# A change to a kernel

A Trainium2 kernel in raw Bass. Each change is traced through the code before it is run; then its result is given, and at the end why.

## The inputs

The reference program's inputs, by name, type and shape:

~~~text
x: float32 [32, 32, 512]
cond_128: float32 [32, 128]
fside_S_0: float32 [32]
L0_cond_weight: float32 [32, 8, 9]
L0_cond_c_weight: float32 [32, 128]
L0_ffn_router_w: float32 [512, 16]
L0_ffn_router_b: float32 [16]
L0_ffn_router_bias: float32 [16]
L0_ffn_ew1: float32 [16, 512, 128]
L0_ffn_eb1: float32 [16, 128]
L0_ffn_ew2: float32 [16, 512, 128]
L0_ffn_eb2: float32 [16, 128]
L0_ffn_ew3: float32 [16, 128, 512]
L0_ffn_eb3: float32 [16, 512]
L0_ffn_sw1: float32 [512, 256]
L0_ffn_sb1: float32 [256]
L0_ffn_sw2: float32 [512, 256]
L0_ffn_sb2: float32 [256]
L0_ffn_sw3: float32 [256, 512]
L0_ffn_sb3: float32 [512]
L1_cond_W0: float32 [128, 128]
L1_cond_b0: float32 [128]
L1_cond_W1: float32 [128, 128]
L1_cond_b1: float32 [128]
L1_cond_W2: float32 [128, 8]
L1_cond_b2: float32 [8]
L1_cond_weight: float32 [8, 32, 32, 1]
L1_cond_bias_k: float32 [8, 32]
L1_ffn_qweight: int32 [8, 512, 16]
L1_ffn_lut4: float32 [512, 16]
L1_ffn_lut8: float32 [512, 256]
L1_ffn_bias: float32 [512]
~~~

## The kernel

This version passes the check below. Parts that the changes do not touch are left out, as marked.

~~~python
from contextlib import ExitStack
import numpy as np
import concourse.bass as bass
from concourse import mybir
F32 = mybir.dt.float32
BF16 = mybir.dt.bfloat16
F32R = mybir.dt.float32r
I32 = mybir.dt.int32
U8 = mybir.dt.uint8
F8 = mybir.dt.float8e4
ALU = mybir.AluOpType
ACT = mybir.ActivationFunctionType
X = mybir.AxisListType.X
P = 128
N, C, L = 32, 32, 512
T = N * C
TT = T // P
NT = P // C
TAPS, GROUPS = 9, 4
S = 4
NB = L // S
D = 128
E, INTER, TOPK = 16, 128, 2
EG = 4
MC = 2
KE = 8
KT = KE * C // P
ET = TOPK * T // P + E - 1
TILE_LOOPS = (ET - 1) // 4 - 1
O = 512
OI = P // 8
QT = O // OI
G8 = 8
NG = O // G8
BITS_LOOP = (QT - 1) // TILE_LOOPS
BITS_FIRST = QT - BITS_LOOP * TILE_LOOPS
PARTS = 3
HALVES = 2
BLOCK = P // G8
NBLOCK = NG // BLOCK
LT = L // P
BIG = 3.0e38
EST_SQ = 64.0 ** 2 + 2.0 ** -11
SMALL = [("cT", N), ("cwT", C), ("W0", D), ("W1", D), ("W2", KE), ("b0", 1), ("b1", 1), ("sb1", MC), ("sb2", MC),
         ("wk", KT * C), ("rw", S * E), ("convb", C), ("b2", KE), ("bk", C), ("rb", E), ("rbias", E)]
CONST = [("ident", P), ("iota", P), ("rev", E), ("thr", TT), ("tri", E * E), ("blk", NT), ("dmask", C), ("pidx", 1),
         ("tbase", TT), ("ksel", KT * P), ("upper", P), ("mhi", 2 * P), ("mlo", 2 * P), ("mbias", 1), ("ones8", G8)]
def spans(table):
    at, out = 0, {}
    for name, width in table:
        out[name] = slice(at, at + width)
        at += width
    return out, at
SM, SMALL_W = spans(SMALL)
CO, CONST_W = spans(CONST)
def bc(ap, axis, n):
    u = ap.unsqueeze(axis)
    shape = list(u.shape)
    shape[axis] = n
    return u.to_broadcast(shape)
class Region:
    def __init__(self, flat, at=0):
        self.flat, self.at = flat, at
    def __call__(self, shape, dt=F32):
        size = int(np.prod(shape[1:]))
        words = size * mybir.dt.size(dt) // 4
        ap = self.flat[0:shape[0], self.at:self.at + words]
        self.at += words
        assert self.at <= self.flat.shape[1]
        if dt != self.flat.dtype:
            ap = ap.bitcast(dt)
        names = " ".join(f"d{i}" for i in range(len(shape) - 1))
        return ap.rearrange(f"p ({names}) -> p {names}", **{f"d{i}": n for i, n in enumerate(shape[1:])})
def build(nc, A):
    with ExitStack() as ctx:
        def sb(name, shape, dt=F32):
            return ctx.enter_context(nc.sbuf_tensor(name, shape, dt))
        def sem(name):
            return ctx.enter_context(nc.semaphore(name))
        psum = ctx.enter_context(nc.psum_tensor("psum", [P, 8, 512], F32))
        bank = [psum[:, i] for i in range(8)]
        xc_rows = nc.dram_tensor("xc_rows", (T, L), F32, kind="Internal").ap()
        y_slots = nc.dram_tensor("y_slots", (ET * P, L), F32, kind="Internal").ap()
# ... lines 84 to 111 left out
        sw12 = sb("sw12", [P, S, 4 * INTER])
        sw3 = sb("sw3", [P, MC, L])
        b3x = sb("b3x", [E + 1, L])
        hs = sb("hs", [P, MC, T])
        al = [a.rearrange("p (n i) -> p n i", n=N) for a in (ctxrep[:], bd[:].rearrange("p t k -> p (t k)"))]
        after_conv = Region(x4[:].rearrange("p n b -> p (n b)"))
        score = sb("score", [P, TT, E])
        ra = sb("ra", [P, TT, E])
# ... lines 120 to 138 left out
        slot_i = sb("slot_i", [P, TOPK, TT], I32)
        sq_i = sb("sq_i", [P, TOPK, TT], I32)
        sr_i = sb("sr_i", [P, TOPK, TT], I32)
        sq_f = sb("sq_f", [P, TOPK, TT])
        sr_f = sb("sr_f", [P, TOPK, TT])
        silu_s = after_conv([P, 2, 512])
        onehot_r = after_conv([P, TOPK, TT, P], BF16)
        onehot_q = after_conv([P, TOPK, TT, 32])
        tok_p = after_conv([P, TOPK, TT, 32], BF16)
        tok_t = after_conv([P, TOPK, TT, 32], BF16)
        tok_of_slot = sb("tok_of_slot", [P, 32], I32)
        eidw = after_conv([P, 32, E])
        eid_f = sb("eid_f", [P, 32])
        expert_of_tile = sb("expert_of_tile", [P, 32], I32)
        after_shared = Region(xcT[:].rearrange("p j t -> p (j t)"))
        spare = Region(hs[:].rearrange("p m t -> p (m t)"))
        yg = [spare([P, L]) for _ in range(4)]
        xg = [after_shared([P, L]) for _ in range(2)] + yg[2:]
        xgT = [after_shared([P, S, P]) for _ in range(2)]
        h12 = [after_shared([P, 2 * INTER]) for _ in range(2)]
        sil = [after_shared([P, INTER]) for _ in range(2)]
        hid = [after_shared([P, INTER]) for _ in range(2)]
        hidT = [after_shared([INTER, P]) for _ in range(2)]
        b12rep = [after_shared([P, 2 * INTER]) for _ in range(2)]
        y_sb = [xc_stage[:, i] for i in range(2)]
        after_al = Region(ctxrep[:])
        qw = after_al([P, QT, L // 32], I32)
        lut4 = after_al([P, NG, G8])
        bits = Region(x4[:].rearrange("p n b -> p (n b)"))([P, QT, L], U8)
        lut4_parts = Region(diag[:].rearrange("p n c -> p (n c)"))([P, NG, PARTS, G8], BF16)
        match = Region(wconv[:].rearrange("p d m -> p (d m)"))([P, 2, 2, P], BF16)
        rounded_words = HALVES * (2 * L + 2 * LT * P + 2 * LT * O) + 2 * P
        rounded_early = Region(nc.alloc_sbuf_tensor_at("rounded_early", [P, HALVES * 2 * 2 * P + 2 * L], F32R,
                                                       offset=sw12_at)[:])
        lut8 = [Region(sw3[:].rearrange("p m l -> p (m l)"), 2 * P * i)([P, 2, P]) for i in range(2)]
        lut8_halves = [rounded_early([P, HALVES, 2, P]) for _ in range(2)]
        hot_hi = [rounded_early([P, L]) for _ in range(2)]
        rounded = Region(nc.alloc_sbuf_tensor_at("rounded", [P, rounded_words], F32R, offset=w12_at)[:])
        place = rounded([P, 2 * P - G8], F32R)
        after_up = Region(w12[:].rearrange("p e j m -> p (e j m)"), rounded_words)
        hot_lo = [after_up([P, L], BF16) for _ in range(4)]
        prod = [rounded([P, HALVES, L], F32R) for _ in range(2)]
        wTh = rounded([P, HALVES, LT, O], F32R)
        wTl = rounded([P, HALVES, LT, O], F32R)
        after_down = Region(w3[:].rearrange("p e l -> p (e l)"))
        xb = after_down([P, TT, L])
        ybias = after_down([P, L])
        w_rows = after_down([P, NBLOCK, L])
        aT_halves = [rounded([P, HALVES, LT, P], F32R) for _ in range(2)]
        sq = [after_down([P, LT, P]) for _ in range(2)]
        sq_sum = [after_down([P, P]) for _ in range(2)]
        high = [after_down([P, 1], I32) for _ in range(2)]
        after_tiles = Region(xcT[:].rearrange("p j t -> p (j t)"))
        wTl_sum = after_tiles([P, LT, O])
        aT = [after_tiles([P, LT, P]) for _ in range(2)]
        ysel = [after_tiles([P, L]) for _ in range(2)]
        s_small = sem("small_loaded")
        s_const = sem("const_loaded")
        s_x4 = [sem(f"x4_loaded{i}") for i in range(4)]
        s_wconv = sem("wconv_loaded")
        s_xrows = sem("x_rows_loaded")
        s_shared = sem("shared_weights_loaded")
        s_b3 = sem("b3_loaded")
        s_w = sem("expert_weights_loaded")
        s_ones = sem("ones_ready")
        s_masks = sem("masks_ready")
        s_ctx = sem("ctx_summed")
# ... lines 206 to 238 left out
        s_gT = sem("gateT_ready")
        s_sup = sem("shared_up_summed")
        s_silu = sem("shared_silu_ready")
        s_hs = sem("shared_hidden_ready")
        s_z = sem("shared_out_summed")
        s_zadd = sem("shared_out_added")
        s_gather = [sem(f"rows_gathered{i}") for i in range(4)]
        s_xTp = sem("rows_turned")
        s_xTe = sem("rows_turned_copied")
        s_b12 = [sem(f"expert_bias_loaded{i}") for i in range(2)]
        s_up = sem("expert_up_summed")
        s_hb = sem("expert_bias_added")
        s_hsilu = sem("expert_silu_ready")
        s_hg = sem("expert_hidden_ready")
        s_hTp = sem("expert_hidden_turned")
        s_hTe = sem("expert_hidden_turned_copied")
        s_down = sem("expert_down_summed")
        s_ye = sem("expert_out_copied")
        s_yw = [sem(f"expert_out_written{i}") for i in range(2)]
        s_back = [sem(f"out_rows_gathered{i}") for i in range(4)]
        s_comb = sem("out_rows_added")
        s_q = sem("packed_bits_loaded")
        s_l4 = sem("lut4_loaded")
        s_l4p = sem("lut4_split")
        s_match = sem("match_weights_ready")
        s_bits = sem("bit_chunks_ready")
        s_lut8 = [sem(f"lut8_loaded{i}") for i in range(2)]
        s_l8hi = sem("table_rounded")
        s_l8 = sem("table_halves_ready")
        s_place = sem("placing_ones_ready")
        s_mh = sem("high_nibbles_matched")
        s_ml = sem("low_nibbles_matched")
        s_hi = sem("high_onehot_ready")
        s_lo = sem("low_onehot_ready")
        s_G = sem("table_rows_summed")
        s_prod = sem("values_chosen")
        s_wblock = sem("weight_rows_summed")
        s_wrows = sem("weight_rows_bank_free")
        s_wl = sem("low_weights_summed")
        s_wlfree = sem("low_weights_bank_free")
        s_wTp = sem("weights_turned")
        s_whi = sem("weights_rounded")
        s_wlo = sem("weight_rests_ready")
        s_aThi = sem("linear_input_rounded")
        s_aTlo = sem("linear_input_rest_ready")
        s_ybias = sem("ybias_loaded")
        s_pool = sem("pool_chain")
        s_xb = sem("residual_bias_ready")
        s_amm = sem("linear_input_summed")
        s_aT = sem("linear_input_ready")
        s_sq = sem("squares_ready")
        s_sqsum = sem("squares_added")
        s_norm = sem("norms_summed")
        s_high = sem("precision_chosen")
        s_ymm = sem("linear_summed")
        s_ylc = sem("low_result_copied")
        s_ysel = sem("result_chosen")
        s_yout = sem("result_ready")
        s_out = [sem(f"result_written{i}") for i in range(2)]
        s_v = sem("vector_chain")
        s_a = sem("scalar_chain")
        def over_tiles(eng, step, last):
            for i in range(4):
                step(0, i)
            with eng.Fori(1, 1 + TILE_LOOPS) as u:
                for i in range(4):
                    step(u, i)
            for k in range(4 * (1 + TILE_LOOPS), last + 1):
                step(k // 4, k % 4)
        block = ctx.enter_context(nc.Block())
        @block.sync
        def _(sp):
            sp.dma_start(small[:], A["small"]).then_inc(s_small, 16)
            sp.dma_start(wconv[:], A["wconv"]).then_inc(s_wconv, 16)
            for i in range(4):
                sp.dma_start(x4[:, 8 * i:8 * i + 8, :], A["x4"][:, 8 * i:8 * i + 8, :]).then_inc(s_x4[i], 16)
            sp.dma_start(sw12[:], A["sw12"]).then_inc(s_shared, 16)
            sp.dma_start(sw3[:], A["sw3"]).then_inc(s_shared, 16)
            sp.dma_start(b3x[:], A["b3x"]).then_inc(s_b3, 16)
            sp.dma_start(x_rows[:], A["x_rows"]).then_inc(s_xrows, 16)
            for e in range(0, E, 2):
                sp.wait_ge(s_stage, e // 2 + 1)
                sp.dma_start(w12[:, e:e + 2], A["w12"][:, e:e + 2]).then_inc(s_w, 16)
                sp.dma_start(w3[:, e:e + 2], A["w3"][:, e:e + 2]).then_inc(s_w, 16)
                if e == 8:
                    sp.wait_ge(s_agg, 1)
                    sp.dma_start(qw, A["q"]).then_inc(s_q, 16)
                    sp.dma_start(lut4, A["lut4"]).then_inc(s_l4, 16)
            sp.wait_ge(s_route, 1)
            sp.wait_ge(s_sup, 2 * MC)
            def step(u, i):
                k, kk, par = 4 * u + i, 2 * u + i // 2, i % 2
                if not isinstance(k, int) or k < ET:
                    if not isinstance(k, int) or k >= 2:
                        sp.wait_ge(s_hb, k - 1)
                    e = sp.value_load(expert_of_tile[0:1, bass.ds(k, 1)], min_val=0, max_val=E - 1)
                    sp.dma_start(b12rep[par], A["b12"][bass.ds(e, 1), :].partition_broadcast(P)).then_inc(s_b12[par], 16)
                if not isinstance(k, int) or k >= 2:
                    sp.wait_ge(s_ye, k - 1)
                    sp.dma_start(y_slots[bass.ds((k - 2) * P, P), :], y_sb[par]).then_inc(s_yw[par], 16)
            over_tiles(sp, step, ET + 1)
            def tables(u, par):
                t = 2 * u + par
                sp.wait_ge(s_l8, t - 1)
                sp.dma_start(lut8[par], A["lut8"][bass.ds(t, 1)].rearrange("a p g m -> p (a g) m")).then_inc(s_lut8[par], 16)
            sp.wait_ge(s_down, ET)
            sp.dma_start(ybias, A["ybias"].partition_broadcast(P)).then_inc(s_ybias, 16)
            with sp.Fori(1, QT // 2) as u:
                tables(u, 0)
                tables(u, 1)
            for t in range(TT):
                sp.wait_ge(s_yout, t + 1)
                sp.dma_start(A["out"][P * t:P * t + P, :], ysel[t % 2]).then_inc(s_out[t % 2], 16)
            for i in range(2):
                sp.wait_ge(s_out[i], 16 * TT // 2)
        @block.gpsimd
        def _(pool):
            nc.gpsimd.memset(ones[:], 1.0).then_inc(s_ones, 1)
            nc.gpsimd.memset(ones_bf[:], 1.0).then_inc(s_ones, 1)
            nc.gpsimd.memset(gate17[:], 1.0).then_inc(s_ones, 1)
            pool.wait_ge(s_const, 16)
            nc.gpsimd.tensor_copy(upper_bf[:], co["upper"]).then_inc(s_masks, 1)
            pool.wait_ge(s_route, 2)
            pool.wait_ge(s_sup, 2 * MC)
            for i in range(2):
                pool.wait_ge(s_xcw[i], 16 * TT // 2)
            for k in range(ET):
                if k == 2:
                    pool.wait_ge(s_z, TT)
                if k >= 4:
                    pool.wait_ge(s_xTp, k - 3)
                nc.gpsimd.indirect_dma_start(xg[k % 4], None, xc_rows,
                                             bass.IndirectOffsetOnAxis(tok_of_slot[:, k:k + 1], 0)).then_inc(s_gather[k % 4], 16)
            pool.wait_ge(s_yw[0], 16 * ((ET + 1) // 2))
            pool.wait_ge(s_yw[1], 16 * (ET // 2))
            pool.wait_ge(s_down, ET)
            pool.wait_ge(s_zadd, TT)
            pool.wait_ge(s_ybias, 16)
            chain = 0
            def gather_back(n):
                t, c = n // TOPK, n % TOPK
                nc.gpsimd.indirect_dma_start(yg[n % 4], None, y_slots,
                                             bass.IndirectOffsetOnAxis(slot_i[:, c, t:t + 1], 0)).then_inc(s_back[n % 4], 16)
            for n in range(4):
                gather_back(n)
# ... lines 384 to 399 left out
        def _(act):
# ... lines 401 to 409 left out
            def stage_rows(t):
                act.wait_ge(s_turn, t + 1)
                if t >= 2:
                    act.wait_ge(s_xcw[t % 2], 16 * (t // 2))
                nc.scalar.activation(xc_stage[:, t % 2], bank[2 + t % 2], ACT.Copy).then_inc(s_stage, 1)
                act.wait_ge(s_stage, t + 1)
                act.dma_start(xc_rows[P * t:P * t + P, :], xc_stage[:, t % 2]).then_inc(s_xcw[t % 2], 16)
# ... lines 417 to 426 left out
            def shared_silu(n):
                act.wait_ge(s_sup, n + 1)
                if n >= 2:
                    act.wait_ge(s_hs, n - 1)
                nc.scalar.activation(silu_s[:, n % 2], bank[2 * (n % 2)], ACT.Silu,
                                     bias=sm["sb1"][:, n % MC:n % MC + 1]).then_inc(s_silu, 1)
# ... lines 433 to 442 left out
            def turned_rows(kk, par):
                k = 2 * kk + par
                act.wait_ge(s_xTp, k + 1)
                if not isinstance(k, int) or k >= 2:
                    act.wait_ge(s_up, k - 1)
                nc.scalar.activation(xgT[par].rearrange("p j t -> p (j t)"), bank[par], ACT.Copy).then_inc(s_xTe, 1)
            def step(u, i):
                k, kk, par = 4 * u + i, 2 * u + i // 2, i % 2
                if not isinstance(k, int) or k + 1 < ET:
                    turned_rows(kk + par, 1 - par)
                if not isinstance(k, int) or k >= 2:
                    act.wait_ge(s_down, k - 1)
                    if not isinstance(k, int) or k >= 4:
                        act.wait_ge(s_yw[par], 16 * (kk - 1))
                    nc.scalar.activation(y_sb[par], bank[5 + par], ACT.Copy).then_inc(s_ye, 1)
                if not isinstance(k, int) or k < ET:
                    act.wait_ge(s_hb, k + 1)
                    if not isinstance(k, int) or k >= 2:
                        act.wait_ge(s_hg, k - 1)
                    nc.scalar.activation(sil[par], h12[par][:, 0:INTER], ACT.Silu).then_inc(s_hsilu, 1)
            act.wait_ge(s_z, TT)
            for t in range(2):
                act.dma_start(lut8[t], A["lut8"][t].rearrange("p g m -> p g m")).then_inc(s_lut8[t], 16)
            turned_rows(0, 0)
            over_tiles(act, step, ET + 1)
            def round_table(u, par):
                act.wait_ge(s_lut8[par], 16 * (u + 1))
                nc.scalar.activation(lut8_halves[par][:, 0], lut8[par], ACT.Copy).then_inc(s_l8hi, 1)
            def step(r, i):
                g = BLOCK * r + i
                act.wait_ge(s_mh, g + 1)
                nc.scalar.activation(hot_hi[i % 2], bank[0], ACT.Relu, bias=co["mbias"]).then_inc(s_hi, 1)
                act.wait_ge(s_ml, g + 1)
                nc.scalar.activation(hot_lo[i % 4], bank[1], ACT.Relu, bias=co["mbias"]).then_inc(s_lo, 1)
                if i % 2 == 0 and (not isinstance(g, int) or 2 <= g < NG - 2):
                    round_table(BLOCK // 4 * r + (i // 2 + 1) // 2, (i // 2 + 1) % 2)
            def copy_rows(r):
                act.wait_ge(s_wblock, r + 1)
                nc.scalar.activation(w_rows[:, bass.ds(r, 1)].rearrange("p a l -> p (a l)"), bank[6],
                                     ACT.Copy).then_inc(s_wrows, 1)
            act.wait_ge(s_up, ET)
            round_table(0, 0)
            round_table(0, 1)
            step(0, 0)
            step(0, 1)
            with act.Fori(0, NBLOCK - 1) as r:
                for i in range(2, BLOCK + 2):
                    step(r, i)
                copy_rows(r)
            for i in range(2, BLOCK):
                step(NBLOCK - 1, i)
            act.wait_ge(s_wlfree, QT + 1)
            nc.scalar.activation(wTl[:, 0], wTl_sum, ACT.Copy).then_inc(s_whi, 1)
# ... lines 496 to 499 left out
            def round_input(t):
                act.wait_ge(s_aT, t + 1)
                if t >= 2:
                    act.wait_ge(s_ymm, 2 * t - 2)
                nc.scalar.activation(aT_halves[t % 2][:, 0], aT[t % 2], ACT.Copy).then_inc(s_aThi, 1)
# ... lines 505 to 520 left out
        def _(dve):
            chain = [0]
            def link(ins):
                chain[0] += 1
                ins.then_inc(s_v, 1)
                dve.wait_ge(s_v, chain[0])
# ... lines 527 to 532 left out
            def conv_out(t):
                dve.wait_ge(s_conv, t + 1)
                if t == 0:
                    dve.wait_ge(s_ctxrep, 2)
                cr = ctxrep[:, P * t:P * t + P].rearrange("p (n c) -> p n c", n=NT)
                v.tensor_tensor(
                    xcT[:, :, P * t:P * t + P].rearrange("p j (n c) -> p n j c", n=NT),
                    bank[t % 2].rearrange("p (n j c) -> p n j c", n=NT, j=S),
                    bc(cr, 2, S), ALU.add).then_inc(s_xcT, 1)
# ... lines 542 to 551 left out
            v.tensor_scalar(att[:], att[:], attw[:, KE + 2:KE + 3], None, ALU.mult).then_inc(s_att, 1)
            v.tensor_copy(match[:, 0].rearrange("p a m -> p (a m)"), co["mhi"]).then_inc(s_match, 1)
            v.tensor_copy(match[:, 1].rearrange("p a m -> p (a m)"), co["mlo"]).then_inc(s_match, 1)
            dve.wait_ge(s_logit, 1)
            link(v.tensor_tensor(score[:], bank[4][:, 0:TT * E].rearrange("p (t e) -> p t e", t=TT),
# ... lines 557 to 570 left out
            def first_max(out, m, n, a, b):
                link(v.tensor_reduce(r1[:], m, X, ALU.max))
                link(v.tensor_tensor(a, m, bc(r1[:], 2, n), ALU.is_equal))
                link(v.tensor_tensor(b, a, bc(co["rev"][:, 0:n], 1, TT), ALU.mult))
                link(v.tensor_reduce(r2[:], b, X, ALU.max))
                link(v.tensor_tensor(out, b, bc(r2[:], 2, n), ALU.is_equal))
# ... lines 577 to 599 left out
            def shared_hidden(n):
                half, m = n // MC, n % MC
                dve.wait_ge(s_silu, n + 1)
                v.scalar_tensor_tensor(hs[:, m, 512 * half:512 * half + 512], bank[2 * (n % 2) + 1],
                                       sm["sb2"][:, m:m + 1], silu_s[:, n % 2], ALU.add, ALU.mult).then_inc(s_hs, 1)
# ... lines 605 to 635 left out
            def make_bit(t, tiles, n):
                move = (6 - n % 8, ALU.logical_shift_left) if n % 8 < 7 else (1, ALU.logical_shift_right)
                packed_bytes = qw[:, bass.ds(t, tiles)].rearrange("p t w -> p (t w)").bitcast(U8)
                packed_bytes = packed_bytes.rearrange("p (w b) -> p w b", b=4)
                out = bits[:, bass.ds(t, tiles)].rearrange("p t (w s) -> p (t w) s", s=32)
                ins = v.tensor_scalar(out[:, :, n], packed_bytes[:, :, n // 8], move[0], 0x40, move[1], ALU.bitwise_and)
                if n == 31:
                    ins.then_inc(s_bits, 1)
            def split_lut4(k):
                ins = v.tensor_copy(lut4_parts[:, :, k], lut4)
                if k == PARTS - 1:
                    ins.then_inc(s_l4p, 1)
                else:
                    link(ins)
                    link(v.tensor_tensor(lut4, lut4, lut4_parts[:, :, k], ALU.subtract))
            dve.wait_ge(s_xrows, 16)
            for t in range(TT):
# ... lines 653 to 657 left out
                v.tensor_tensor(x_rows[:, t], x_rows[:, t], bank[t % 4], ALU.add).then_inc(s_zadd, 1)
            def step(u, i):
                k, kk, par = 4 * u + i, 2 * u + i // 2, i % 2
                if not isinstance(k, int) or k >= 1:
                    dve.wait_ge(s_hTp, k)
                    if not isinstance(k, int) or k >= 3:
                        dve.wait_ge(s_down, k - 2)
                    v.tensor_copy(hidT[1 - par], bank[4][:, 0:P]).then_inc(s_hTe, 1)
                if not isinstance(k, int):
                    for n in range(8 * i, 8 * i + 8):
                        make_bit(BITS_LOOP * u + BITS_FIRST - BITS_LOOP, BITS_LOOP, n)
                elif 1 <= k <= PARTS:
                    dve.wait_ge(s_l4, 16)
                    split_lut4(k - 1)
                if not isinstance(k, int) or k < ET:
                    dve.wait_ge(s_up, k + 1)
                    dve.wait_ge(s_b12[par], 16 * (kk + 1))
                    if not isinstance(k, int) or k >= 2:
                        dve.wait_ge(s_hg, k - 1)
                    v.tensor_tensor(h12[par], bank[2 + par][:, 0:2 * INTER], b12rep[par], ALU.add).then_inc(s_hb, 1)
                    dve.wait_ge(s_hsilu, k + 1)
                    v.tensor_tensor(hid[par], sil[par], h12[par][:, INTER:2 * INTER], ALU.mult).then_inc(s_hg, 1)
            over_tiles(dve, step, ET)
            link(v.tensor_scalar(place, co["pidx"].to_broadcast([P, 2 * P - G8]), 0.0, None, ALU.mult))
            v.tensor_copy(place[:, P - G8:P], co["ones8"]).then_inc(s_place, 1)
            def split_table(t, par):
                dve.wait_ge(s_l8hi, t + 1)
                v.tensor_tensor(lut8_halves[par][:, 1], lut8[par], lut8_halves[par][:, 0].bitcast(F32),
                                ALU.subtract).then_inc(s_l8, 1)
            def copy_weights(t):
                dve.wait_ge(s_wl, t + 1)
                v.tensor_reduce(wTl_sum[:, :, bass.ds(OI * t, OI)].rearrange("p i (g c) -> p i g c", g=2),
                                bank[7][:, 0:LT * 2 * PARTS * G8].rearrange("p (i g k c) -> p i g c k", g=2, k=PARTS, c=G8),
                                X, ALU.add).then_inc(s_wlfree, 1)
            def step(r, i):
                g = BLOCK * r + i
                t = BLOCK // 2 * r + i // 2
                dve.wait_ge(s_G, g + 1)
                dve.wait_ge(s_lo, g + 1)
                v.tensor_tensor(prod[i % 2], bc(hot_lo[i % 4], 1, HALVES), psum[:, 2 + 2 * (i % 2):4 + 2 * (i % 2)],
                                ALU.mult).then_inc(s_prod, 1)
                if i % 2 == 1 and (not isinstance(g, int) or t + 2 < QT):
                    split_table(t + 2, i // 2 % 2)
                if i % 2 == 0 and (not isinstance(g, int) or g >= 1):
                    copy_weights(t - 1)
            v.memset(r1[:], 0.0).then_inc(s_wrows, 1)
            v.memset(r2[:], 0.0).then_inc(s_wlfree, 1)
            split_table(0, 0)
            split_table(1, 1)
            step(0, 0)
            with dve.Fori(0, NBLOCK - 1) as r:
                for i in range(1, BLOCK + 1):
                    step(r, i)
            for i in range(1, BLOCK):
                step(NBLOCK - 1, i)
            copy_weights(QT - 1)
            dve.wait_ge(s_whi, 1)
# ... lines 715 to 719 left out
            def linear_in(t):
                dve.wait_ge(s_amm, t + 1)
                if t >= 2:
                    dve.wait_ge(s_aTlo, t - 1)
                    dve.wait_ge(s_sq, t - 1)
                v.tensor_tensor(aT[t % 2], bank[t % 2].rearrange("p (j k) -> p j k", j=LT),
                                bc(aggbrep[:, P * t:P * t + P], 1, LT), ALU.add).then_inc(s_aT, 1)
                dve.wait_ge(s_aThi, t + 1)
                v.tensor_tensor(aT_halves[t % 2][:, 1], aT[t % 2], aT_halves[t % 2][:, 0].bitcast(F32),
                                ALU.subtract).then_inc(s_aTlo, 1)
            def add_squares(t):
                dve.wait_ge(s_sq, t + 1)
                if t >= 2:
                    dve.wait_ge(s_norm, t - 1)
                v.tensor_reduce(sq_sum[t % 2], sq[t % 2].rearrange("p j t -> p t j"), X, ALU.add).then_inc(s_sqsum, 1)
# ... lines 735 to 750 left out
        def _(pe):
            mm = nc.tensor.matmul
            pe.wait_ge(s_small, 16)
            mm(bank[5][0:N, 0:C], sm["cT"], sm["cwT"], start=True, stop=True).then_inc(s_ctx, 1)
            mm(bank[6][:, 0:N], sm["W0"], sm["cT"], start=True, stop=True).then_inc(s_h1, 1)
            pe.wait_ge(s_h1T, 1)
            mm(bank[6][:, 0:N], sm["W1"], h1T[:], start=True, stop=True).then_inc(s_h2, 1)
            pe.wait_ge(s_ones, 3)
            pe.wait_ge(s_diag, 1)
            for h in range(2):
                mm(bank[4 + 3 * h], ones[0:N, :], diag[0:N, 16 * h:16 * h + 16, :].rearrange("p n c -> p (n c)"),
                   start=True, stop=True).then_inc(s_ctxrep_mm, 1)
            pe.wait_ge(s_wconv, 16)
            def conv(t):
                pe.wait_ge(s_x4[t // 2], 16)
                if t >= 2:
                    pe.wait_ge(s_xcT, t - 1)
                for k in range(NT):
                    for d in range(3):
                        last = mm(bank[t % 2][:, P * k:P * k + P], x4[:, NT * t + k, d:d + NB], wconv[:, d],
                                  start=(d == 0), stop=(d == 2))
                last.then_inc(s_conv, 1)
            def turn(t):
# ... lines 774 to 782 left out
                for j in range(S):
                    last = mm(bank[4][:, E * t:E * t + E], xcT[:, j, P * t:P * t + P], sm["rw"][:, E * j:E * j + E],
                              start=(j == 0), stop=(j == S - 1))
                if t == TT - 1:
                    last.then_inc(s_logit, 1)
            for t in range(TT):
# ... lines 789 to 791 left out
                if t == 3:
                    pe.wait_ge(s_h2T, 1)
                    mm(bank[5][0:N, 0:KE], h2T[:], sm["W2"], start=True, stop=True).then_inc(s_attl, 1)
            turn(TT - 1)
            def shared_up(n):
# ... lines 797 to 803 left out
                for w in range(2):
                    for j in range(S):
                        last = mm(bank[2 * (n % 2) + w], sw12[:, j, 256 * w + P * m:256 * w + P * m + P],
                                  xcT[:, j, 512 * half:512 * half + 512], start=(j == 0), stop=(j == S - 1))
                last.then_inc(s_sup, 1)
            def shared_down(t):
                pe.wait_ge(s_hs, 2 if t < 4 else 4)
                if t < 4:
                    pe.wait_ge(s_gT, 2)
                else:
                    pe.wait_ge(s_zadd, t - 3)
                for m in range(MC):
                    mm(bank[t % 4], hs[:, m, P * t:P * t + P], sw3[:, m], start=(m == 0), stop=False)
                mm(bank[t % 4], gateT[:, P * t:P * t + P], b3x[:], start=False, stop=True).then_inc(s_z, 1)
            shared_up(0)
            pe.wait_ge(s_att, 1)
            nc.tensor.transpose(bank[6][0:KE, 0:N], att[:], ident[0:N, 0:N]).then_inc(s_attTp, 1)
            pe.wait_ge(s_attT, 1)
            for k in range(KT):
                mm(bank[5][:, N * k:N * k + N], co["ksel"][0:KE, P * k:P * k + P], attT[:], start=True, stop=True)
            last = mm(bank[6][0:N, 0:C], attT[:], sm["bk"][0:KE], start=True, stop=True)
            last.then_inc(s_attrep, 2)
            shared_up(1)
            pe.wait_ge(s_al, 3)
            for t in range(TT):
                for k in range(KT):
                    last = mm(bank[5][:, C * t:C * t + C], al[k][:, NT * t:NT * t + NT, :].rearrange("p n i -> p (n i)"),
                              sm["wk"][:, C * k:C * k + C], start=(k == 0), stop=(k == KT - 1))
            last.then_inc(s_agg, 1)
            for h in range(2):
                mm(bank[6 + h], ones[0:N, :], diag[0:N, 16 * h:16 * h + 16, :].rearrange("p n c -> p (n c)"),
                   start=True, stop=True).then_inc(s_agg, 1)
            pe.wait_ge(s_sel, 1)
            pe.wait_ge(s_masks, 1)
            pe.wait_ge(s_aggbrep, 2)
            sel = sel_bf[:].rearrange("p t e -> p (t e)")
            mm(bank[7][:, 0:TT * E], upper_bf[:], sel, start=True, stop=False)
            for t in range(1, TT):
                last = mm(bank[7][:, t * E:TT * E], ones_bf[:], sel[:, 0:(TT - t) * E], start=False, stop=(t == TT - 1))
            last.then_inc(s_rank, 1)
            for t in range(TT):
                last = mm(bank[6][:, 0:E], ones_bf[:], sel[:, t * E:t * E + E], start=(t == 0), stop=(t == TT - 1))
            last.then_inc(s_rank, 1)
            shared_up(2)
# ... lines 848 to 860 left out
            for c in range(TOPK):
                for t in range(TT):
                    for part in (tok_p, tok_t):
                        last = mm(bank[4][:, 0:32], onehot_r[:, c, t], part[:, c, t],
                                  start=(n == 0), stop=(n == 2 * TOPK * TT - 1))
                        n += 1
# ... lines 867 to 872 left out
            def turn_rows(u, i):
                k, par = 4 * u + i, i % 2
                pe.wait_ge(s_gather[i], 16 * (u + 1))
                if not isinstance(k, int) or k >= 2:
                    pe.wait_ge(s_xTe, k - 1)
                for j in range(S):
                    last = nc.tensor.transpose(bank[par][:, P * j:P * j + P], xg[i][:, P * j:P * j + P], ident)
                last.then_inc(s_xTp, 1)
            def expert_of(k):
                return pe.value_load(expert_of_tile[0:1, bass.ds(k, 1)], min_val=0, max_val=E - 1)
            def step(u, i):
                k, kk, par = 4 * u + i, 2 * u + i // 2, i % 2
                if not isinstance(k, int) or k >= 2:
                    e_down = expert_of(k - 2)
                if not isinstance(k, int) or k < ET:
                    e_up = expert_of(k)
                if not isinstance(k, int) or k + 1 < ET:
                    turn_rows(u + (i + 1) // 4, (i + 1) % 4)
                if not isinstance(k, int) or k >= 2:
                    pe.wait_ge(s_hTe, k - 1)
                    if not isinstance(k, int) or k >= 4:
                        pe.wait_ge(s_ye, k - 3)
                    mm(bank[5 + par], hidT[par], w3[:, bass.ds(e_down, 1), :].rearrange("p a l -> p (a l)"),
                       start=True, stop=True).then_inc(s_down, 1)
                if not isinstance(k, int) or 1 <= k <= ET:
                    pe.wait_ge(s_hg, k)
                    nc.tensor.transpose(bank[4][:, 0:P], hid[1 - par], ident).then_inc(s_hTp, 1)
                if not isinstance(k, int) or k < ET:
                    pe.wait_ge(s_xTe, k + 1)
                    if not isinstance(k, int) or k >= 2:
                        pe.wait_ge(s_hb, k - 1)
                    for j in range(S):
                        last = mm(bank[2 + par][:, 0:2 * INTER], xgT[par][:, j],
                                  w12[:, bass.ds(e_up, 1), j, :].rearrange("p a m -> p (a m)"),
                                  start=(j == 0), stop=(j == S - 1))
                    last.then_inc(s_up, 1)
            turn_rows(0, 0)
            over_tiles(pe, step, ET)
            last_down = lambda: step((ET + 1) // 4, (ET + 1) % 4)
            def match_high(g, t, par):
                if not isinstance(g, int) or g >= 1:
                    pe.wait_ge(s_hi, g)
                mm(bank[0], match[:, 0, par], bits[:, bass.ds(t, 1), :].rearrange("p a i -> p (a i)").bitcast(F8),
                   start=True, stop=True).then_inc(s_mh, 1)
            def match_low(g, t, par):
                if not isinstance(g, int) or g >= 1:
                    pe.wait_ge(s_lo, g)
                mm(bank[1], match[:, 1, par], bits[:, bass.ds(t, 1), :].rearrange("p a i -> p (a i)").bitcast(F8),
                   start=True, stop=True).then_inc(s_ml, 1)
            def look_up(g, t, i):
                pe.wait_ge(s_hi, g + 1)
                if i % 2 == 0:
                    pe.wait_ge(s_l8, t + 1)
                for h in range(HALVES):
                    last = mm(bank[2 + 2 * (i % 2) + h], lut8_halves[i // 2 % 2][:, h, i % 2], hot_hi[i % 2],
                              start=True, stop=True)
                last.then_inc(s_G, 1)
            def dequantise(r, i):
                g = BLOCK * r + i
                t = BLOCK // 2 * r + i // 2
                more = lambda n: not isinstance(g, int) or g + n < NG
                if more(2):
                    match_high(g + 2, t + 1, i % 2)
                if more(1):
                    look_up(g + 1, BLOCK // 2 * r + (i + 1) // 2, (i + 1) % BLOCK)
                if more(2):
                    match_low(g + 2, t + 1, i % 2)
                pe.wait_ge(s_lo, g + 1)
                if i % 2 == 0:
                    pe.wait_ge(s_wlfree, t + 1)
                for j in range(LT):
                    at = PARTS * G8 * (2 * j + i % 2)
                    last = mm(bank[7][:, at:at + PARTS * G8], hot_lo[i % 4][:, P * j:P * j + P],
                              lut4_parts[:, bass.ds(g, 1)].rearrange("p a k c -> p (a k c)"), start=True, stop=True)
                if i % 2 == 1:
                    last.then_inc(s_wl, 1)
                pe.wait_ge(s_prod, g + 1)
                if i == 0:
                    pe.wait_ge(s_wrows, r + 1)
                for h in range(HALVES):
                    last = mm(bank[6], place[:, P - G8 - G8 * i:2 * P - G8 - G8 * i], prod[i % 2][:, h],
                              start=(i == 0 and h == 0), stop=(i == BLOCK - 1 and h == HALVES - 1))
                if i == BLOCK - 1:
                    last.then_inc(s_wblock, 1)
            pe.wait_ge(s_match, 2)
            pe.wait_ge(s_bits, 1 + TILE_LOOPS)
            pe.wait_ge(s_l4p, 1)
            match_high(0, 0, 0)
            match_low(0, 0, 0)
            last_down()
            match_high(1, 0, 1)
            look_up(0, 0, 0)
            match_low(1, 0, 1)
            pe.wait_ge(s_ye, ET)
            pe.wait_ge(s_place, 1)
            with pe.Fori(0, NBLOCK - 1) as r:
                for i in range(BLOCK):
                    dequantise(r, i)
            for i in range(BLOCK):
                dequantise(NBLOCK - 1, i)
            pe.wait_ge(s_wrows, NBLOCK + 1)
            for j in range(LT):
                for r in range(NBLOCK):
                    last = nc.tensor.transpose(bank[5 - j][:, P * r:P * r + P], w_rows[:, r, P * j:P * j + P], ident)
                last.then_inc(s_wTp, 1)
            def linear_in(t):
                pe.wait_ge(s_comb, TOPK * (t + 1))
                if t >= 2:
                    pe.wait_ge(s_aT, t - 1)
                for j in range(LT):
                    last = mm(bank[t % 2][:, P * j:P * j + P], x_rows[:, t, P * j:P * j + P], bd[:, t], start=True, stop=True)
                last.then_inc(s_amm, 1)
            linear_in(0)
            for t in range(TT):
                if t + 1 < TT:
                    linear_in(t + 1)
                pe.wait_ge(s_aTlo, t + 1)
                if t >= 2:
                    pe.wait_ge(s_ylc, t - 1)
                    pe.wait_ge(s_ysel, t - 1)
                for b, w, ready in ((6, wTl, 1), (3, wTh, 1 + LT)):
                    pe.wait_ge(s_wlo, ready)
                    terms = [(j, ha, hw) for j in range(LT) for ha, hw in ((1, 0), (0, 1), (0, 0))]
                    for n, (j, ha, hw) in enumerate(terms):
                        last = mm(bank[b + t % 2], aT_halves[t % 2][:, ha, j], w[:, hw, j],
                                  start=(n == 0), stop=(n == len(terms) - 1))
                    last.then_inc(s_ymm, 1)
                    if b == 6:
                        pe.wait_ge(s_sqsum, t + 1)
                        if t == 0:
                            pe.wait_ge(s_wlo, 2)
                        else:
                            pe.wait_ge(s_high, t)
                        mm(bank[5][:, 0:1], sq_sum[t % 2], ones[:, 0:1], start=True, stop=True).then_inc(s_norm, 1)
def conv_weights(w):
    out = np.zeros((S, C, 3, S, C), w.dtype)
    pad, per = TAPS // 2, C // GROUPS
    for o in range(C):
        g = o // per
        for j in range(S):
            for k in range(TAPS):
                rel = j + k - pad
                out[rel % S, g * per:(g + 1) * per, rel // S + 1, j, o] = w[o, :, k]
    return out.reshape(P, 3, P)
def packed(table, parts, dtype=np.float32):
    at, width = spans(table)
    out = np.zeros((P, width), dtype)
    for name, a in parts.items():
        a = a.reshape(a.shape[0], -1)
        out[:a.shape[0], at[name].start:at[name].start + a.shape[1]] = a
    return out
def constants():
    p = np.arange(P)
    bits = lambda x, k: x >> k & 1
    match = np.zeros((2, P, 2, P), np.float32)
    for half in range(2):
        for plane in range(4):
            for par in range(2):
                for o in range(G8):
                    row = (4 * half + plane) * OI + par * G8 + o
                    match[half, row, par, 16 * o:16 * o + 16] = np.where(bits(np.arange(16), plane), 0.5, -0.5)
    ksel = np.zeros((KE, KT, KE // KT, C), np.float32)
    for k in range(KE):
        ksel[k, k // (KE // KT), k % (KE // KT)] = 1
    ones = np.array([bin(x).count("1") for x in range(16)])
    return packed(CONST, {
        "ident": np.eye(P), "iota": np.tile(p, (P, 1)), "rev": np.tile(E - np.arange(E), (P, 1)),
        "thr": np.tile(P * np.arange(TT), (P, 1)), "tri": np.tile(np.tri(E, k=-1).reshape(-1), (P, 1)),
        "blk": p[:, None] // C == np.arange(NT), "dmask": p[:, None] % C == np.arange(C), "pidx": p[:, None],
        "tbase": np.tile(P * np.arange(TT), (P, 1)), "ksel": ksel, "upper": p[:, None] < p,
        "mlo": match[0], "mhi": match[1], "mbias": 1 - ones[p % 16][:, None], "ones8": p[:, None] // 16 == np.arange(G8)})
def layout(i):
    a = {k: np.ascontiguousarray(v) for k, v in i.items()}
# ... lines 1046 to 1051 left out
    q = a["L1_ffn_qweight"]
    lut8 = np.zeros((NG, G8, 16, G8, 16), a["L1_ffn_lut8"].dtype)
    lut4 = np.zeros((G8, 16, NG, G8), a["L1_ffn_lut4"].dtype)
    l8 = a["L1_ffn_lut8"].reshape(NG, G8, 16, 16)
    l4 = a["L1_ffn_lut4"].reshape(NG, G8, 16)
    for o in range(G8):
        lut8[:, o, :, o, :] = l8[:, o]
        lut4[o, :, :, o] = l4[:, o].T
    small = packed(SMALL, {
# ... lines 1061 to 1066 left out
    return {
        "small": small, "const": constants(), "x4": x4.reshape(P, N, NB + 2), "wconv": conv_weights(a["L0_cond_weight"]),
        "x_rows": a["x"].reshape(TT, P, L).transpose(1, 0, 2), "w12": ew12.transpose(1, 0, 2, 3),
        "w3": a["L0_ffn_ew3"].transpose(1, 0, 2), "sw12": sw12, "sw3": a["L0_ffn_sw3"].reshape(MC, P, L).transpose(1, 0, 2),
        "b3x": np.concatenate([a["L0_ffn_eb3"], a["L0_ffn_sb3"][None]]),
        "b12": np.concatenate([a["L0_ffn_eb1"], a["L0_ffn_eb2"]], -1),
        "q": q.reshape(8, QT, OI, L // 32).transpose(0, 2, 1, 3).reshape(P, QT, L // 32),
        "lut8": lut8.reshape(QT, 2, P, P).transpose(0, 2, 1, 3), "lut4": lut4.reshape(P, NG, G8), "ybias": a["L1_ffn_bias"],
    }
def kernel(**inputs):
# ... lines 1077 to 1079 left out
    arrays, A = {}, {}
    for name, a in layout(inputs).items():
        a = np.ascontiguousarray(a)
        arrays[f"in_{name}"] = a
        A[name] = nc.dram_tensor(f"in_{name}", a.shape, mybir.dt.from_np(a.dtype), kind="ExternalInput").ap()
    A["out"] = nc.dram_tensor("out", (T, L), F32, kind="ExternalOutput").ap()
# ... lines 1086 to 1089 left out
~~~

## The check

Each version is built for the chip and then run in the instruction-level simulator with its race detector on. The run must end, and the outputs must be finite and agree with the reference within bounds. A version can fail by a data race, a semaphore race, a deadlock, NaN or inf, wrong values, a read of memory that it has not written, or a refusal by the build. The simulator fills memory that was never written with NaN and refuses most reads of bytes that still belong to an earlier tile.

## Change 1, to the kernel above

~~~diff
--- before.py
+++ after.py
@@ -166,13 +166,14 @@
         lut4 = after_al([P, NG, G8])
         bits = Region(x4[:].rearrange("p n b -> p (n b)"))([P, QT, L], U8)
         lut4_parts = Region(diag[:].rearrange("p n c -> p (n c)"))([P, NG, PARTS, G8], BF16)
+        bits_now = [Region(sw3[:].rearrange("p m l -> p (m l)"), 4 * P + P * i)([P, L], U8) for i in range(2)]
         match = Region(wconv[:].rearrange("p d m -> p (d m)"))([P, 2, 2, P], BF16)
         rounded_words = HALVES * (2 * L + 2 * LT * P + 2 * LT * O) + 2 * P
         rounded_early = Region(nc.alloc_sbuf_tensor_at("rounded_early", [P, HALVES * 2 * 2 * P + 2 * L], F32R,
                                                        offset=sw12_at)[:])
         lut8 = [Region(sw3[:].rearrange("p m l -> p (m l)"), 2 * P * i)([P, 2, P]) for i in range(2)]
-        lut8_halves = [rounded_early([P, HALVES, 2, P]) for _ in range(2)]
-        hot_hi = [rounded_early([P, L]) for _ in range(2)]
+        lut8_halves = [rounded_early([P, HALVES, 2, P], F32R) for _ in range(2)]
+        hot_hi = [rounded_early([P, L], F32R) for _ in range(2)]
         rounded = Region(nc.alloc_sbuf_tensor_at("rounded", [P, rounded_words], F32R, offset=w12_at)[:])
         place = rounded([P, 2 * P - G8], F32R)
         after_up = Region(w12[:].rearrange("p e j m -> p (e j m)"), rounded_words)
@@ -266,6 +267,7 @@
         s_l8hi = sem("table_rounded")
         s_l8 = sem("table_halves_ready")
         s_place = sem("placing_ones_ready")
+        s_now = [sem(f"bits_moved{i}") for i in range(2)]
         s_mh = sem("high_nibbles_matched")
         s_ml = sem("low_nibbles_matched")
         s_hi = sem("high_onehot_ready")
@@ -337,15 +339,23 @@
                     sp.wait_ge(s_ye, k - 1)
                     sp.dma_start(y_slots[bass.ds((k - 2) * P, P), :], y_sb[par]).then_inc(s_yw[par], 16)
             over_tiles(sp, step, ET + 1)
+            def move_bits(u, par):
+                t = 2 * u + par
+                if not isinstance(t, int) or t >= 2:
+                    sp.wait_ge(s_ml, 2 * t - 2)
+                sp.dma_start(bits_now[par], bits[:, bass.ds(t, 1)].rearrange("p a i -> p (a i)")).then_inc(s_now[par], 16)
             def tables(u, par):
                 t = 2 * u + par
                 sp.wait_ge(s_l8, t - 1)
                 sp.dma_start(lut8[par], A["lut8"][bass.ds(t, 1)].rearrange("a p g m -> p (a g) m")).then_inc(s_lut8[par], 16)
+            for par in range(2):
+                move_bits(0, par)
             sp.wait_ge(s_down, ET)
             sp.dma_start(ybias, A["ybias"].partition_broadcast(P)).then_inc(s_ybias, 16)
             with sp.Fori(1, QT // 2) as u:
-                tables(u, 0)
-                tables(u, 1)
+                for par in range(2):
+                    tables(u, par)
+                    move_bits(u, par)
             for t in range(TT):
                 sp.wait_ge(s_yout, t + 1)
                 sp.dma_start(A["out"][P * t:P * t + P, :], ysel[t % 2]).then_inc(s_out[t % 2], 16)
@@ -909,15 +919,17 @@
             turn_rows(0, 0)
             over_tiles(pe, step, ET)
             last_down = lambda: step((ET + 1) // 4, (ET + 1) % 4)
-            def match_high(g, t, par):
+            def match_high(g, u, j, par):
                 if not isinstance(g, int) or g >= 1:
                     pe.wait_ge(s_hi, g)
-                mm(bank[0], match[:, 0, par], bits[:, bass.ds(t, 1), :].rearrange("p a i -> p (a i)").bitcast(F8),
+                if par == 0:
+                    pe.wait_ge(s_now[j], 16 * (u + 1))
+                mm(bank[0], match[:, 0, par], bits_now[j].bitcast(F8),
                    start=True, stop=True).then_inc(s_mh, 1)
-            def match_low(g, t, par):
+            def match_low(g, j, par):
                 if not isinstance(g, int) or g >= 1:
                     pe.wait_ge(s_lo, g)
-                mm(bank[1], match[:, 1, par], bits[:, bass.ds(t, 1), :].rearrange("p a i -> p (a i)").bitcast(F8),
+                mm(bank[1], match[:, 1, par], bits_now[j].bitcast(F8),
                    start=True, stop=True).then_inc(s_ml, 1)
             def look_up(g, t, i):
                 pe.wait_ge(s_hi, g + 1)
@@ -932,11 +944,12 @@
                 t = BLOCK // 2 * r + i // 2
                 more = lambda n: not isinstance(g, int) or g + n < NG
                 if more(2):
-                    match_high(g + 2, t + 1, i % 2)
+                    n = i // 2 + 1
+                    match_high(g + 2, BLOCK // 4 * r + n // 2, n % 2, i % 2)
                 if more(1):
                     look_up(g + 1, BLOCK // 2 * r + (i + 1) // 2, (i + 1) % BLOCK)
                 if more(2):
-                    match_low(g + 2, t + 1, i % 2)
+                    match_low(g + 2, (i // 2 + 1) % 2, i % 2)
                 pe.wait_ge(s_lo, g + 1)
                 if i % 2 == 0:
                     pe.wait_ge(s_wlfree, t + 1)
@@ -955,12 +968,11 @@
                 if i == BLOCK - 1:
                     last.then_inc(s_wblock, 1)
             pe.wait_ge(s_match, 2)
-            pe.wait_ge(s_bits, 1 + TILE_LOOPS)
             pe.wait_ge(s_l4p, 1)
-            match_high(0, 0, 0)
+            match_high(0, 0, 0, 0)
             match_low(0, 0, 0)
             last_down()
-            match_high(1, 0, 1)
+            match_high(1, 0, 0, 1)
             look_up(0, 0, 0)
             match_low(1, 0, 1)
             pe.wait_ge(s_ye, ET)
~~~

### Trace

1. The hunks in order.
- Buffers: `bits_now` is two [P, 512] U8 tiles in `sw3`, at words 512 and 640. `lut8_halves` and `hot_hi` become F32R views of `rounded_early`.
- Semaphores: `s_now[0..1]` are added.
- SP: `move_bits` copies one `bits` tile into `bits_now[par]`. It is called twice after `over_tiles(sp, step, ET + 1)`, then twice per trip of the tables loop.
- PE: `match_high` and `match_low` read `bits_now[j]`, and `match_high` with `par == 0` waits on `s_now[j]`. The indices in `dequantise` and in the calls before the loop change.
- PE: `pe.wait_ge(s_bits, 1 + TILE_LOOPS)` is removed.

2. Constants: T = 1024, P = 128, TT = 8, ET = 2·1024/128 + 15 = 31. TILE_LOOPS = 30//4 − 1 = 6. QT = 512/16 = 32, NG = 64, BLOCK = 16, NBLOCK = 4. BITS_LOOP = 31//6 = 5 and BITS_FIRST = 2.

3. Space of `bits_now`. `sw3` has MC·L = 1024 words per partition. `lut8` takes words 0–511. A U8 row of 512 bytes is 128 words, so the tiles lie at 512–639 and 640–767. They overlap neither `lut8` nor each other, and the Region assert holds. Old readers of `sw3` are the `shared_down` matmuls, which end with `s_z` at 8. The gathers for tiles 2 and up wait on `s_z` at TT, so any SP step that sees the last expert outputs comes after them.

4. F32R operands. Is the type change legal and complete? `lut8_halves[par][:, 0]` is written by `nc.scalar.activation(..., ACT.Copy)`, and half 1 by `split_table`, which reads half 0 through `.bitcast(F32)`. `hot_hi` is written by the Relu activation. The look-up matmul takes `lut8_halves[...]` as stationary and `hot_hi[i % 2]` as moving, so both sides are F32R. The same pairing of a rounded half and its rest is used for `wTh` and `aT_halves`. With a one-hot of 0 and 1 the two halves restore the table value closely. Nothing printed makes this a refusal or a visible error.

5. The removed `s_bits` wait. Does anything else order the bit writes before the copy? The bits of tiles 2–31 are made on VectorE in trips u = 1..6 at start tile 5u − 3, so the last are tiles 27–31 in trip 6. In the same VectorE queue, later steps copy `hidT` and increment `s_hTe`, which PE needs before the last down matmuls. The Trainium skill's PSUM page gives VectorE a strict FIFO queue, and the passing kernel already lets only the `n == 31` instruction signal for all 32. SP's own wait on `s_ye` at 31 comes behind these steps. The bits of the first two tiles are made in lines left out. So the copy has an ordering path, provided SP gets that far.

6. When does SP issue the first copy? The order on SP is `over_tiles(sp, step, ET + 1)` and then `move_bits(0, par)`. The static tail of `over_tiles` runs k from 4·7 = 28 to 32. At k = 32 the step executes `sp.wait_ge(s_ye, k - 1)`, that is `s_ye` ≥ 31, and then stores tile 30. Only after that wait passes are `move_bits(0, 0)` and `move_bits(0, 1)` issued.

7. Who brings `s_ye` to 31? ACT's step for k ≥ 2 waits `act.wait_ge(s_down, k - 1)` and then copies `bank[5 + par]` with `.then_inc(s_ye, 1)`. The first is k = 2 with `s_down` ≥ 1, a middle one is k = 16 with `s_down` ≥ 15, and the last is k = 32 with `s_down` ≥ 31. So the 31st increment of `s_ye` needs `s_down` = 31.

8. Who brings `s_down` to 31? PE increments it once per step with k ≥ 2, for tile k − 2. `over_tiles(pe, step, ET)` ends at k = 31, leaving `s_down` at 30. The 31st increment is in `last_down()`, which is `step((ET + 1) // 4, (ET + 1) % 4)` = `step(8, 0)`, with k = 32. No other printed instruction increments `s_down`.

9. What stands before `last_down()` on PE? After the waits on `s_match` and `s_l4p` come `match_high(0, 0, 0, 0)`, `match_low(0, 0, 0)`, and only then `last_down()`. In the new `match_high`, `par == 0` gives `pe.wait_ge(s_now[j], 16 * (u + 1))` = `s_now[0]` ≥ 16.

10. Can `s_now[0]` reach 16 from elsewhere? Its only increment is in `move_bits` with `par` = 0, on SP, whose first issue stands behind `s_ye` ≥ 31. The cycle is: PE waits for `s_now[0]`; SP waits for `s_ye` = 31 before issuing the copy; ACT waits for `s_down` = 31; PE would raise it in `last_down()`, behind its own wait. Could PE pass the wait and run ahead? The skill's TensorE page allows only LDWEIGHTS to be pulled ahead of in-flight matmuls, and matmuls stay in program order, so the down matmul cannot overtake. The old wait on `s_bits` had no such dependency: 7 increments come from VectorE by trip 6, before tile 30.

11. Is the neighbourhood able to break the cycle? VectorE's last step, k = 31, needs `s_hTp` ≥ 31 and `s_down` ≥ 29; both are met, and it gives `s_hTe` = 31. That does not feed SP. GpSimd waits on `s_yw` and `s_down` at ET, also behind the cycle.

12. The rest of the copies, briefly. In `dequantise` i = 0, r = 0: n = 1, u = 0, j = 1 for g + 2 = 2, tile 1, which agrees. For i = 14, r = 1: n = 8, u = 4 + 4 = 8, j = 0, tile 16 for g + 2 = 32, which agrees. Reuse waits `s_ml` ≥ 2t − 2: for t = 2 both low matches of tile 0 are done, and the high matches precede them on PE. For t = 31 the wait is 60, which covers tile 29. The steady state looks consistent.

13. Weighing: space, types, indices and slot reuse close. The first copy is queued on SP behind a wait that needs PE's last down matmul, while PE waits for that copy ahead of it. The cycle PE → SP → ACT → PE has no way out and arises on every schedule, before any `bits_now` value is used. The forecast is a deadlock.

Verdict before the run: it deadlocks (chance of passing: 3 in 100).

### Result

The version deadlocked.

~~~text
DeadlockException: Deadlock detected!
simulate(): machine quiescent with 11 timeline(s) still parked — deadlock:
  Core 0: ACT waits for PE, PE waits for SP, SP waits for ACT.
  The program has branches, so an instruction said to be still to come may never run.
  Core 0: ACT is stuck at I-913 (EventSemaphore, just before kernel.py:467): expert_down_summed (Sem168) is 30 and must be >= 31. PE I-3284 (Matmult, kernel.py:905) would add 1, but comes 7 instructions after I-3265, where PE is stuck.
  Core 0: PE is stuck at I-3265 (Matmult, kernel.py:927): bits_moved0 (Sem187) is 0 and must be >= 16. SP I-337 (DMACopy, kernel.py:346) would add 16, but comes 1 instruction after I-336, where SP is stuck; 1 more instruction would add to it.
  Core 0: SP is stuck at I-336 (DMACopy, kernel.py:340): expert_out_copied (Sem169) is 30 and must be >= 31. ACT I-914 (Activation, kernel.py:467) would add 1, but comes 1 instruction after I-913, where ACT is stuck.
  Core 0: DVE is stuck at I-1721 (TensorTensor, kernel.py:695): table_rounded (Sem184) is 0 and must be >= 1. ACT I-917 (Activation, kernel.py:480) would add 1, but comes 3 instructions after I-913, where ACT is stuck; 
~~~

## Trying a fix

Step 10 found this cycle: PE waits for `bits_moved0` (0 of 16), SP for `expert_out_copied` (30 of 31), ACT for `expert_down_summed` (30 of 31). A repair must issue `last_down()`, which needs no copied bits, before PE's first wait on `s_now[0]`; reordering PE suffices.

~~~diff
--- before.py
+++ after.py
@@ -970,7 +970,7 @@
             pe.wait_ge(s_match, 2)
             pe.wait_ge(s_l4p, 1)
+            last_down()
             match_high(0, 0, 0, 0)
             match_low(0, 0, 0)
-            last_down()
             match_high(1, 0, 0, 1)
             look_up(0, 0, 0)
~~~

`last_down()` needs only `s_hTe` at 31 and `s_ye` at 29, so `s_down` reaches 31, ACT raises `s_ye` to 31, and SP issues both first copies. The same chain orders the bit writes and the old `sw3` reads before them. Banks 0 and 1 are already free, and the loop waits close. What remains is a fault hidden in the F32R views, or in the first bits, likely made early on VectorE; neither weighs much. Chance of passing: 86 in 100.

The patched version passed the check.

The pass confirms that reordering PE breaks the cycle, and that the F32R views and the slot reuse hold in the simulator; the patched version was not run on a chip. It cures the fault and adds no wait. It gives up issuing the first two matches ahead of the last down matmul. Issuing SP's first copies before its k = 32 step would be another place, so the sentence before the patch that a repair must issue `last_down()` before PE's first wait on `s_now[0]` was too strict. The remark on the first bits guesses at left-out lines.

## Why change 1 failed

The deciding rule comes from the code: each queue stays at its unmet wait, so nothing placed behind that wait can help to meet it.

In the kernel before the change, the same early match waited on `s_bits`, which VectorE raised without needing `last_down()`. That is why the match could safely stand ahead of it.

A chip would hang too: the Trainium skill's page on debugging hangs names unsatisfiable semaphore waits as a cause, and its TensorE page keeps matmuls in program order.

The trace in hindsight. Steps 6 to 10 decided it, and they hold. Step 8's count recomputes: k = 2 to 31 gives 30 increments. Step 5 rests on left-out lines for the bits of the first two tiles, and step 10's count of 7 on `s_bits` takes its first increment from those lines. The first run showed that the build accepts the F32R operands of step 4. Their values and the slot reuse of step 12 were reached only in the patched version, which passed with them and without any wait on `s_bits` before the copies.

To carry over. When a queue gains a wait on a DMA, list every wait that stands before that DMA on its issuing queue, and check that none needs, directly or through other queues, an instruction placed after the new wait, such as one peeled off and issued late.
